# Buffering of the attention value tile in the software-pipelined first phase (macaron FFN, attention, FFN) of a hand-scheduled kernel

A Trainium2 kernel in Tile, reviewed for correctness before it was run.

## The reference

~~~python
import numpy as np
import jax
import jax.numpy as jnp
def _softmax(x, axis=-1):
    return jax.nn.softmax(x, axis=axis)
def _gelu(x):
    return jax.nn.gelu(x, approximate=True)
def _silu(x):
    return jax.nn.silu(x)
def _sigmoid(x):
    return jax.nn.sigmoid(x)
def _layernorm(x, axis=-1, eps=1e-05):
    m = jnp.mean(x, axis=axis, keepdims=True)
    v = jnp.var(x, axis=axis, keepdims=True)
    return (x - m) / jnp.sqrt(v + eps)
def _scatter_add(tgt, idx, src, axis=0):
    return tgt.at[idx].add(src)
def _segment_sum(src, seg, n):
    return jax.ops.segment_sum(src, seg, n)
kernel_name = 'mk_macaron_d2_jaxref_r8_dedac5'
def setup_inputs(seed: int=0):
    np.random.seed(seed)
    _w = jnp.asarray
    def _L0_attn_setup():
        import jax, jax.numpy as jnp
        import numpy as np
        B, S, D = (2, 256, 128)
        NH, KVH = (16, 4)
        HD = D // NH
        ROPE_BASE = 10000.0
        def rotate_half(x):
            half = x.shape[-1] // 2
            x1, x2 = (x[..., :half], x[..., half:])
            return jnp.concatenate((-x2, x1), axis=-1)
        def rope_cache(seq_len, head_dim, base, dtype):
            half = head_dim // 2
            inv_freq = 1.0 / base ** (jnp.arange(half, dtype=jnp.float32) / max(1, half))
            t = jnp.arange(seq_len, dtype=jnp.float32)
            freqs = jnp.einsum('i,j->ij', t, inv_freq)
            emb = jnp.concatenate((freqs, freqs), axis=-1)
            cos = jnp.cos(emb)[None, None].astype(dtype)
            sin = jnp.sin(emb)[None, None].astype(dtype)
            return (sin, cos)
        key = jax.random.key(seed)
        ks = jax.random.split(key, 5)
        s = 0.02
        return {'x': jax.random.normal(ks[0], (B, S, D), dtype=jnp.float32), 'Wq': jax.random.normal(ks[1], (D, D), dtype=jnp.float32) * s, 'Wk': jax.random.normal(ks[2], (D, KVH * HD), dtype=jnp.float32) * s, 'Wv': jax.random.normal(ks[3], (D, KVH * HD), dtype=jnp.float32) * s, 'Wo': jax.random.normal(ks[4], (D, D), dtype=jnp.float32) * s}
    _L0_attn_in = _L0_attn_setup()
    def _L0_ffn_setup():
        import jax, jax.numpy as jnp
        import numpy as np
        D_MODEL = 128
        M = 64
        INNER = 16
        key = jax.random.key(seed)
        ks = jax.random.split(key, 9)
        def init(k, shape, fan_in):
            bound = 1.0 / np.sqrt(fan_in)
            return jax.random.uniform(k, shape, jnp.float32, -bound, bound)
        x = jax.random.normal(ks[0], (16, 512, D_MODEL), dtype=jnp.float32)
        Win = init(ks[1], (D_MODEL, M), D_MODEL)
        bin_ = init(ks[2], (M,), D_MODEL)
        W1 = init(ks[3], (M, INNER), 1)
        b1 = init(ks[4], (M, INNER), 1)
        W2 = init(ks[5], (M, INNER), INNER)
        b2 = init(ks[6], (M,), INNER)
        Wout = init(ks[7], (M, D_MODEL), M)
        bout = init(ks[8], (D_MODEL,), M)
        return {'x': x, 'Win': Win, 'bin_': bin_, 'W1': W1, 'b1': b1, 'W2': W2, 'b2': b2, 'Wout': Wout, 'bout': bout}
    _L0_ffn_in = _L0_ffn_setup()
    def _L1_attn_setup():
        import jax, jax.numpy as jnp
        import numpy as np
        B, T, D, P, ALPHA, PR = (4, 512, 128, 64, 4, 64)
        key = jax.random.key(seed)
        ks = jax.random.split(key, 9)
        g = lambda k, shape, scale: jax.random.normal(k, shape, jnp.float32) * scale
        return {'x': jax.random.normal(ks[0], (B, T, D), jnp.float32), 'W_toP': g(ks[1], (D, P), D ** (-0.5)), 'W_U': g(ks[2], (D, P, ALPHA), D ** (-0.5)), 'W_F': g(ks[3], (D, P), D ** (-0.5)), 'W_V': g(ks[4], (P, ALPHA), 1.0), 'W_lam': g(ks[5], (P, PR), P ** (-0.5)), 'B_mat': g(ks[6], (P, PR), P ** (-0.5)), 'C_mat': g(ks[7], (PR, P), PR ** (-0.5)), 'W_fromP': g(ks[8], (P, D), P ** (-0.5))}
    _L1_attn_in = _L1_attn_setup()
    def _L1_ffn_setup():
        import jax, jax.numpy as jnp
        import numpy as np
        NUM_EXPERTS = 8
        EXPERT_CAPACITY = 2.0
        DIM = 128
        HIDDEN_DIM = 512
        key = jax.random.key(seed)
        k_x, k_g, k_w1, k_w2 = jax.random.split(key, 4)
        n, t, d, f, e = (8, 128, DIM, HIDDEN_DIM, NUM_EXPERTS)
        x = jax.random.normal(k_x, (n, t, d), dtype=jnp.float32)
        gate_w = jax.random.normal(k_g, (e, d), dtype=jnp.float32) * 0.02
        w1 = jax.random.normal(k_w1, (e, d, f), dtype=jnp.float32) * 0.02
        w2 = jax.random.normal(k_w2, (e, f, d), dtype=jnp.float32) * 0.02
        return {'x': x, 'gate_w': gate_w, 'w1': w1, 'w2': w2}
    _L1_ffn_in = _L1_ffn_setup()
    _d = {'L0_attn_x': _L0_attn_in['x'], 'L0_attn_Wq': _L0_attn_in['Wq'], 'L0_attn_Wk': _L0_attn_in['Wk'], 'L0_attn_Wv': _L0_attn_in['Wv'], 'L0_attn_Wo': _L0_attn_in['Wo'], 'L0_ffn_Win': _L0_ffn_in['Win'], 'L0_ffn_bin_': _L0_ffn_in['bin_'], 'L0_ffn_W1': _L0_ffn_in['W1'], 'L0_ffn_b1': _L0_ffn_in['b1'], 'L0_ffn_W2': _L0_ffn_in['W2'], 'L0_ffn_b2': _L0_ffn_in['b2'], 'L0_ffn_Wout': _L0_ffn_in['Wout'], 'L0_ffn_bout': _L0_ffn_in['bout'], 'L1_attn_W_toP': _L1_attn_in['W_toP'], 'L1_attn_W_U': _L1_attn_in['W_U'], 'L1_attn_W_F': _L1_attn_in['W_F'], 'L1_attn_W_V': _L1_attn_in['W_V'], 'L1_attn_W_lam': _L1_attn_in['W_lam'], 'L1_attn_B_mat': _L1_attn_in['B_mat'], 'L1_attn_C_mat': _L1_attn_in['C_mat'], 'L1_attn_W_fromP': _L1_attn_in['W_fromP'], 'L1_ffn_gate_w': _L1_ffn_in['gate_w'], 'L1_ffn_w1': _L1_ffn_in['w1'], 'L1_ffn_w2': _L1_ffn_in['w2']}
    _x0 = _d['L0_attn_x']
    _d['L0_attn_x'] = jax.random.normal(jax.random.fold_in(jax.random.key(seed), 1), (16, 512, 128), dtype=_x0.dtype)
    del _x0
    return _d
def reference(L0_attn_x, L0_attn_Wq, L0_attn_Wk, L0_attn_Wv, L0_attn_Wo, L0_ffn_Win, L0_ffn_bin_, L0_ffn_W1, L0_ffn_b1, L0_ffn_W2, L0_ffn_b2, L0_ffn_Wout, L0_ffn_bout, L1_attn_W_toP, L1_attn_W_U, L1_attn_W_F, L1_attn_W_V, L1_attn_W_lam, L1_attn_B_mat, L1_attn_C_mat, L1_attn_W_fromP, L1_ffn_gate_w, L1_ffn_w1, L1_ffn_w2):
    def _L0_attn_ref(x, Wq, Wk, Wv, Wo):
        import jax, jax.numpy as jnp
        import numpy as np
        B, S, D = (2, 256, 128)
        NH, KVH = (16, 4)
        HD = D // NH
        ROPE_BASE = 10000.0
        def rotate_half(x):
            half = x.shape[-1] // 2
            x1, x2 = (x[..., :half], x[..., half:])
            return jnp.concatenate((-x2, x1), axis=-1)
        def rope_cache(seq_len, head_dim, base, dtype):
            half = head_dim // 2
            inv_freq = 1.0 / base ** (jnp.arange(half, dtype=jnp.float32) / max(1, half))
            t = jnp.arange(seq_len, dtype=jnp.float32)
            freqs = jnp.einsum('i,j->ij', t, inv_freq)
            emb = jnp.concatenate((freqs, freqs), axis=-1)
            cos = jnp.cos(emb)[None, None].astype(dtype)
            sin = jnp.sin(emb)[None, None].astype(dtype)
            return (sin, cos)
        bsz, seq_len, _ = x.shape
        scale = HD ** (-0.5)
        q = (x @ Wq).reshape(bsz, seq_len, NH, HD).transpose(0, 2, 1, 3)
        k = (x @ Wk).reshape(bsz, seq_len, KVH, HD).transpose(0, 2, 1, 3)
        v = (x @ Wv).reshape(bsz, seq_len, KVH, HD).transpose(0, 2, 1, 3)
        sin, cos = rope_cache(seq_len, HD, ROPE_BASE, q.dtype)
        q = q * cos + rotate_half(q) * sin
        k = k * cos + rotate_half(k) * sin
        rep = NH // KVH
        k = jnp.repeat(k, rep, axis=1)
        v = jnp.repeat(v, rep, axis=1)
        att = jnp.einsum('bhqd,bhkd->bhqk', q, k) * scale
        causal = jnp.tril(jnp.ones((seq_len, seq_len), dtype=bool))
        att = jnp.where(causal, att, jnp.finfo(att.dtype).min)
        att = jax.nn.softmax(att, axis=-1)
        y = jnp.einsum('bhqk,bhkd->bhqd', att, v)
        y = y.transpose(0, 2, 1, 3).reshape(bsz, seq_len, NH * HD)
        return y @ Wo
    def _L0_ffn_ref(x, Win, bin_, W1, b1, W2, b2, Wout, bout):
        import jax, jax.numpy as jnp
        import numpy as np
        D_MODEL = 128
        M = 64
        INNER = 16
        s = jnp.einsum('btd,dm->btm', x, Win) + bin_
        h = jax.nn.relu(s[..., None] * W1 + b1)
        g = jnp.einsum('btmh,mh->btm', h, W2) + b2
        out = jnp.einsum('btm,md->btd', g, Wout) + bout
        return out
    def _L1_attn_ref(x, W_toP, W_U, W_F, W_V, W_lam, B_mat, C_mat, W_fromP):
        import jax, jax.numpy as jnp
        import numpy as np
        B, T, D, P, ALPHA, PR = (4, 512, 128, 64, 4, 64)
        pre = jnp.einsum('btd,dp->btp', x, W_toP)
        U = jnp.einsum('btd,dpa->btpa', x, W_U)
        Fg = jax.nn.sigmoid(jnp.einsum('btd,dp->btp', x, W_F))
        Y = U * W_V
        t = Y.sum(-1) + pre
        lam = jax.nn.sigmoid(jnp.einsum('btp,pr->btr', Fg, W_lam))
        u_in = jnp.einsum('btp,pr->btr', t, B_mat)
        def step(s, inp):
            l, u = inp
            s = l * s + u
            return (s, s)
        s0 = jnp.zeros((x.shape[0], PR), x.dtype)
        _, s_seq = jax.lax.scan(step, s0, (lam.transpose(1, 0, 2), u_in.transpose(1, 0, 2)))
        s_seq = s_seq.transpose(1, 0, 2)
        t_tilde = t + jnp.einsum('btr,rp->btp', s_seq, C_mat)
        h = jnp.einsum('btp,pd->btd', t_tilde, W_fromP)
        return h
    def _L1_ffn_ref(x, gate_w, w1, w2):
        import jax, jax.numpy as jnp
        import numpy as np
        NUM_EXPERTS = 8
        EXPERT_CAPACITY = 2.0
        DIM = 128
        HIDDEN_DIM = 512
        n, t, d = x.shape
        e = gate_w.shape[0]
        k = int(EXPERT_CAPACITY * t / e)
        scores = jnp.einsum('ntd,ed->nte', x, gate_w)
        probs = jax.nn.softmax(scores, axis=-1)
        g, m = jax.lax.top_k(probs.transpose(0, 2, 1), k)
        batch_idx = jnp.arange(n)[:, None, None]
        xin = x[batch_idx, m]
        h = jnp.einsum('nekd,edf->nekf', xin, w1)
        h = jax.nn.gelu(h, approximate=False)
        h = jnp.einsum('nekf,efd->nekd', h, w2)
        out_tok = g[..., None] * h
        out = jnp.zeros((n, t, d), dtype=x.dtype).at[batch_idx, m].add(out_tok)
        return out
    x = L0_attn_x
    x = x + 0.5 * _L0_ffn_ref(_layernorm(x, axis=-1), L0_ffn_Win, L0_ffn_bin_, L0_ffn_W1, L0_ffn_b1, L0_ffn_W2, L0_ffn_b2, L0_ffn_Wout, L0_ffn_bout)
    x = x + _L0_attn_ref(_layernorm(x, axis=-1), L0_attn_Wq, L0_attn_Wk, L0_attn_Wv, L0_attn_Wo)
    x = x + 0.5 * _L0_ffn_ref(_layernorm(x, axis=-1), L0_ffn_Win, L0_ffn_bin_, L0_ffn_W1, L0_ffn_b1, L0_ffn_W2, L0_ffn_b2, L0_ffn_Wout, L0_ffn_bout)
    x = x + 0.5 * _L1_ffn_ref(_layernorm(x, axis=-1), L1_ffn_gate_w, L1_ffn_w1, L1_ffn_w2)
    x = x + _L1_attn_ref(_layernorm(x, axis=-1), L1_attn_W_toP, L1_attn_W_U, L1_attn_W_F, L1_attn_W_V, L1_attn_W_lam, L1_attn_B_mat, L1_attn_C_mat, L1_attn_W_fromP)
    x = x + 0.5 * _L1_ffn_ref(_layernorm(x, axis=-1), L1_ffn_gate_w, L1_ffn_w1, L1_ffn_w2)
    return x
_drawn_inputs = setup_inputs
def setup_inputs(seed=0):
    import zlib
    import numpy as np
    out = dict(_drawn_inputs(seed))
    spreads = {}
    factors = {'L0_attn_Wq': 8.0,
     'L0_attn_Wk': 8.0,
     'L0_attn_Wv': 5.475,
     'L0_attn_Wo': 5.554,
     'L0_ffn_bin_': 6.747,
     'L1_ffn_gate_w': 8.0,
     'L1_ffn_w1': 8.0,
     'L1_ffn_w2': 8.0}
    for name, (base, spread) in spreads.items():
        noise = np.random.default_rng([zlib.crc32(name.encode()), seed]).standard_normal(out[name].shape)
        drawn = base * np.exp(spread * noise) if base else spread * noise
        out[name] = jnp.asarray(drawn.astype(out[name].dtype))
    for name, factor in factors.items():
        out[name] = (out[name] * factor).astype(out[name].dtype)
    return out
~~~

## The kernel before

This version deadlocked:

~~~text
DeadlockException: Deadlock detected!
Tile va_1426 (needed by I-1429, InstTensorCopy from kernel.py::273) is waiting for a slot of tag 'va' (without tag= or offset=, a tile's tag is its name) of pool 'p1_w2' (bufs=2); all of that tag's slots are held by va_391, va_814.
Tile ps_sc_1465 (needed by I-1466, InstMatmult from kernel.py::308) is waiting for a slot of tag 'ps_sc' (without tag= or offset=, a tile's tag is its name) of pool 'p1_sc' (bufs=2); all of that tag's slots are held by ps_sc_1438, ps_sc_1453.
If the tiles on a line above must be live at the same time, raise bufs= for their tag or give some of them another tag.
  line 655, in kernel: with _tile.TileContext(nc) as tc:
~~~

~~~python
from contextlib import ExitStack
import concourse.bass as bass
import concourse.tile as tile
from concourse import mybir
from concourse.masks import make_causal_mask, make_identity
from concourse._compat import with_exitstack
F32 = mybir.dt.float32
U32 = mybir.dt.uint32
BF16 = mybir.dt.bfloat16
AF = mybir.ActivationFunctionType
ALU = mybir.AluOpType
AX = mybir.AxisListType
P = 128
S = 512
NT = S // P
D = 128
M = 64
HALF = 8
HD = 8
NR = 4
NG = 4
NH = NR * NG
NQP = 10
MXR = 96
E = 8
F = 512
NF = F // P
CAP = 128
EPS = 1e-5
NEG = -1.0e30
@with_exitstack
def tile_macaron(
    ctx: ExitStack,
    tc: tile.TileContext,
    x_in, wq_in, wk_in, wv_in, wo_in,
    win_in, bin_in, kw1_in, kb1_in, kw2_in, kb2_in, wout_in, bout_in,
    wtop_in, wu_in, wf_in, wvv_in, wlam_in, bmat_in, cmat_in, wfrom_in,
    gate_in, mw1_in, mw2_in,
    rope_in, rows_in,
    out,
):
    nc = tc.nc
    B = x_in.shape[0]
    PSUM = bass.MemoryType.PSUM
    const = ctx.enter_context(tc.tile_pool(name="const", bufs=1))
    x = []
    for b in range(B):
        xt = const.tile([P, NT, D], F32, name=f"x{b}")
        nc.sync.dma_start(out=xt, in_=x_in[b].rearrange("(c p) d -> p c d", p=P))
        x.append(xt)
    xnd = [tc.dram_tile([S, D], F32, name=f"xnd{b}") for b in range(B)]
    ident = const.tile([P, P], F32, name="ident")
    make_identity(nc, ident)
    mhalf = const.tile([P, NT], F32, name="mhalf")
    nc.gpsimd.memset(mhalf, -0.5)
    gate_sb = const.tile([E, D], F32, name="gate_sb")
    nc.scalar.dma_start(out=gate_sb, in_=gate_in)
    gateT = const.tile([D, E], F32, name="gateT")
    scores = const.tile([P, NT, B, E], F32, name="scores")
    probs = const.tile([P, NT, B * E], F32, name="probs")
    tokT = const.tile([CAP, B * E], F32, name="tokT")
    tokI = const.tile([CAP, B * E], U32, name="tokI")
    gainT = const.tile([CAP, B * E], F32, name="gainT")
    def layernorm(small, xt, dst):
        st = small.tile([P, NT, 6], F32, name="ln_st")
        mv = small.tile([P, NT, 2], F32, name="ln_mv")
        for c in range(NT):
            nc.vector.bn_stats(out=st[:, c, :], in_=xt[:, c, :])
        for c in range(NT):
            nc.vector.bn_aggr(out=mv[:, c, :], in_=st[:, c, :])
        ve = small.tile([P, NT], F32, name="ln_ve")
        nc.vector.tensor_scalar_add(ve, mv[:, :, 1], EPS)
        rstd = small.tile([P, NT], F32, name="ln_rstd")
        nc.gpsimd.tensor_tensor(rstd, ve, mhalf, ALU.pow)
        for c in range(NT):
            nc.vector.tensor_scalar(
                dst[:, c, :], xt[:, c, :], mv[:, c, 0:1], rstd[:, c : c + 1],
                ALU.subtract, ALU.mult,
            )
    def transposed(psum, tag, src, dst, copy):
        ps = psum.tile([P, NT, P], F32, name="ps_t", tag=tag)
        for c in range(NT):
            nc.tensor.transpose(ps[:, c, :], src[:, c, :], ident)
        copy(dst, ps.rearrange("p c q -> p (c q)"))
    def gate_scores(psum, tag, xnT, b):
        ps = psum.tile([P, NT, E], F32, name="ps_g", tag=tag)
        for c in range(NT):
            nc.tensor.matmul(ps[:, c, :], lhsT=xnT[:, bass.ts(c, P)], rhs=gateT, start=True, stop=True)
        nc.vector.tensor_copy(scores[:, :, b, :], ps)
    with ExitStack() as ph:
        cst = ph.enter_context(tc.tile_pool(name="p1_const", bufs=1))
        small = ph.enter_context(tc.tile_pool(name="p1_small", bufs=4))
        w2p = ph.enter_context(tc.tile_pool(name="p1_w2", bufs=2))
        w1p = ph.enter_context(tc.tile_pool(name="p1_w1", bufs=1))
        hp = ph.enter_context(tc.tile_pool(name="p1_h", bufs=4))
        ptp = ph.enter_context(tc.tile_pool(name="p1_pt", bufs=2))
        mm = ph.enter_context(tc.tile_pool(name="p1_mm", bufs=2, space=PSUM))
        avp = ph.enter_context(tc.tile_pool(name="p1_av", bufs=1, space=PSUM))
        kap = ph.enter_context(tc.tile_pool(name="p1_ka", bufs=1, space=PSUM))
        scp = ph.enter_context(tc.tile_pool(name="p1_sc", bufs=2, space=PSUM))
        stp = ph.enter_context(tc.tile_pool(name="p1_st", bufs=2, space=PSUM))
        win = cst.tile([D, 2, M], F32, name="win")
        binc = cst.tile([P, 1], F32, name="binc")
        kw1 = cst.tile([P, HALF], F32, name="kw1")
        kb1 = cst.tile([P, HALF], F32, name="kb1")
        kw2 = cst.tile([P, HALF], F32, name="kw2")
        for a in range(2):
            rows = slice(a * M, (a + 1) * M)
            cols = slice(a * HALF, (a + 1) * HALF)
            nc.scalar.dma_start(out=win[:, a, :], in_=win_in)
            nc.scalar.dma_start(out=binc[rows, :], in_=bin_in.unsqueeze(1))
            nc.scalar.dma_start(out=kw1[rows, :], in_=kw1_in[:, cols])
            nc.scalar.dma_start(out=kb1[rows, :], in_=kb1_in[:, cols])
            nc.scalar.dma_start(out=kw2[rows, :], in_=kw2_in[:, cols])
        kb2 = cst.tile([M, 1], F32, name="kb2")
        nc.scalar.dma_start(out=kb2, in_=kb2_in.unsqueeze(1))
        wout = cst.tile([P, D], F32, name="wout")
        for a in range(2):
            nc.scalar.dma_start(out=wout[a * M : (a + 1) * M, :], in_=wout_in)
        bout = cst.tile([1, D], F32, name="bout")
        nc.scalar.dma_start(out=bout, in_=bout_in.unsqueeze(0))
        rbias = cst.tile([P, HALF], F32, name="rbias")
        nc.vector.scalar_tensor_tensor(rbias, in0=kw1, scalar=binc, in1=kb1, op0=ALU.mult, op1=ALU.add)
        w2w = cst.tile([P, HALF, D], F32, name="w2w")
        for u in range(HALF):
            nc.vector.tensor_scalar(w2w[:, u, :], wout, kw2[:, u : u + 1], 0.5, ALU.mult, ALU.mult)
        ones = cst.tile([1, P], F32, name="ones1")
        nc.gpsimd.memset(ones, 1.0)
        kcr = cst.tile([1, D], F32, name="kcr")
        kcst = cst.tile([P, NT, D], F32, name="kcst")
        KR = NR * HD
        wq = cst.tile([D, NH, HD], F32, name="wq")
        nc.scalar.dma_start(out=wq, in_=wq_in.rearrange("k (h d) -> k h d", d=HD))
        wk = cst.tile([D, 2, NR, HD], F32, name="wk")
        nc.scalar.dma_start(out=wk[:, 0, :, :], in_=wk_in.rearrange("k (h d) -> k h d", d=HD))
        wv = cst.tile([D, KR], F32, name="wv")
        nc.scalar.dma_start(out=wv, in_=wv_in)
        wo = cst.tile([D, D], F32, name="wo")
        nc.scalar.dma_start(out=wo, in_=wo_in)
        rope = cst.tile([P, 2, S], F32, name="rope")
        nc.scalar.dma_start(out=rope, in_=rope_in)
        hh = HD // 2
        wqr = cst.tile([D, NH, HD], F32, name="wqr")
        nc.vector.tensor_copy(wqr[:, :, 0:hh], wq[:, :, hh:HD])
        nc.vector.tensor_copy(wqr[:, :, hh:HD], wq[:, :, 0:hh])
        nc.vector.tensor_copy(wk[:, 1, :, 0:hh], wk[:, 0, :, hh:HD])
        nc.vector.tensor_copy(wk[:, 1, :, hh:HD], wk[:, 0, :, 0:hh])
        identb = cst.tile([P, P], BF16, name="identb")
        make_identity(nc, identb)
        causal = cst.tile([P, P], BF16, name="causal")
        make_causal_mask(nc, causal, NEG)
        QP, KP = [], []
        for i in range(NQP):
            t = cst.tile([P, NG, S], BF16, name=f"qp{i}")
            nc.gpsimd.memset(t[MXR - 32 : MXR, :, :], 0.0)
            QP.append(t)
        for i in range(3):
            t = cst.tile([P, NR, S], BF16, name=f"kp{i}")
            nc.vector.memset(t[MXR - 32 : MXR, :, :], 0.0)
            nc.vector.memset(t[MXR : MXR + 3, :, :], 1.0)
            KP.append(t)
        ROWS = slice(0, MXR + 3)
        def packed(b):
            return [QP[(NR * b + r) % NQP] for r in range(NR)], KP[b % 3]
        psg = mm.tile([D, E], F32, name="ps_gate", tag="mm")
        nc.tensor.transpose(psg, gate_sb, ident[0:E, 0:E])
        nc.vector.tensor_copy(gateT, psg)
        psc = mm.tile([1, D], F32, name="ps_kc", tag="mm")
        nc.tensor.matmul(psc, lhsT=kb2, rhs=wout[0:M, :], start=True, stop=True)
        nc.vector.tensor_add(kcr, psc, bout)
        psc = mm.tile([P, D], F32, name="ps_kc2", tag="mm")
        nc.tensor.matmul(psc, lhsT=ones, rhs=kcr, start=True, stop=True)
        for c in range(NT):
            nc.vector.tensor_scalar_mul(kcst[:, c, :], psc, 0.5)
        def norm(xt):
            st = small.tile([P, NT, 6], F32, name="ln_st")
            mv = small.tile([P, NT, 2], F32, name="ln_mv")
            for c in range(NT):
                nc.vector.bn_stats(out=st[:, c, :], in_=xt[:, c, :])
            yield
            for c in range(NT):
                nc.vector.bn_aggr(out=mv[:, c, :], in_=st[:, c, :])
            rstd = small.tile([P, NT], F32, name="ln_rstd")
            nc.vector.tensor_scalar_add(rstd, mv[:, :, 1], EPS)
            nc.gpsimd.tensor_tensor(rstd, rstd, mhalf, ALU.pow)
            yield
            yield
            xl = w2p.tile([P, NT, D], F32, name="kan_x")
            for c in range(NT):
                nc.vector.tensor_scalar(xl[:, c, :], xt[:, c, :], mv[:, c, 0:1], rstd[:, c : c + 1],
                                        ALU.subtract, ALU.mult)
            yield
            yield
            xT = yield from turned(xl, "kan_xT", w2p)
            return xl, xT
        def turned(src, name, pool):
            ps = mm.tile([P, NT, P], F32, name="ps_t", tag="mm")
            for c in range(NT):
                nc.tensor.transpose(ps[:, c, :], src[:, c, :], ident)
            yield
            dst = pool.tile([P, S], F32, name=name)
            nc.scalar.copy(dst, ps.rearrange("p c q -> p (c q)"))
            yield
            return dst
        def kan(b):
            _, xT = yield from norm(x[b])
            nc.gpsimd.tensor_tensor(x[b], x[b], kcst, ALU.add)
            ps = mm.tile([P, S], F32, name="ps_s", tag="mm")
            nc.tensor.matmul(ps, lhsT=win.rearrange("d a m -> d (a m)"), rhs=xT, start=True, stop=True)
            yield
            sk = w2p.tile([P, S], F32, name="kan_s")
            nc.scalar.copy(sk, ps)
            yield
            po = kap.tile([P, NT, D], F32, name="ps_ko")
            for u in range(HALF):
                h = hp.tile([P, S], F32, name="kan_h")
                nc.scalar.activation(h, sk, AF.Relu, bias=rbias[:, u : u + 1], scale=kw1[:, u : u + 1])
                yield
                for c in range(NT):
                    nc.tensor.matmul(po[:, c, :], lhsT=h[:, bass.ts(c, P)], rhs=w2w[:, u, :],
                                     start=(u == 0 and c == 0), stop=(u == HALF - 1), skip_group_check=True)
                yield
            nc.vector.tensor_add(x[b], po, x[b])
            yield
        def parts(src, r, dst, copies):
            copies(dst[:, 0, :], src)
            yield
            nc.gpsimd.tensor_tensor(r, src, dst[:, 0, :], ALU.subtract)
            yield
            copies(dst[:, 1, :], r)
            yield
            nc.gpsimd.tensor_tensor(dst[:, 2, :], r, dst[:, 1, :], ALU.subtract)
            yield
        def pack(to, scr, rows, first):
            for i in range(3):
                for j in range(3):
                    w = scr[i if first else j][rows]
                    k = (i * 3 + j) * HD
                    nc.sync.dma_start(out=to[k : k + HD, :, :], in_=w.rearrange("(h d) t -> d h t", d=HD))
        def attn_in(b, st):
            _, xT = yield from norm(x[b])
            pk = mm.tile([2 * KR, S], F32, name="ps_pk", tag="mm")
            nc.tensor.matmul(pk, lhsT=wk.rearrange("k w h d -> k (w h d)"), rhs=xT, start=True, stop=True)
            yield
            ka = w1p.tile([KR, S], F32, name="rope_ka")
            nc.vector.tensor_mul(ka, pk[0:KR, :], rope[0:KR, 0, :])
            kb = w1p.tile([KR, S], F32, name="rope_kb")
            nc.vector.tensor_mul(kb, pk[KR : 2 * KR, :], rope[KR : 2 * KR, 1, :])
            pa = mm.tile([P, S], F32, name="ps_pa", tag="mm")
            nc.tensor.matmul(pa, lhsT=wq.rearrange("k h d -> k (h d)"), rhs=xT, start=True, stop=True)
            yield
            k = w1p.tile([KR, S], F32, name="k")
            nc.gpsimd.tensor_tensor(k, ka, kb, ALU.add)
            ta = w1p.tile([P, S], F32, name="rope_a")
            nc.vector.tensor_mul(ta, pa, rope[:, 0, :])
            pb = mm.tile([P, S], F32, name="ps_pb", tag="mm")
            nc.tensor.matmul(pb, lhsT=wqr.rearrange("k h d -> k (h d)"), rhs=xT, start=True, stop=True)
            yield
            tb = w1p.tile([P, S], F32, name="rope_b")
            nc.vector.tensor_mul(tb, pb, rope[:, 1, :])
            pv = mm.tile([P, NT, KR], F32, name="ps_v", tag="mm")
            for c in range(NT):
                nc.tensor.matmul(pv[:, c, :], lhsT=xT[:, bass.ts(c, P)], rhs=wv, start=True, stop=True)
            yield
            q = w1p.tile([P, S], F32, name="q")
            nc.gpsimd.tensor_tensor(q, ta, tb, ALU.add)
            kpart = w1p.tile([KR, 3, S], BF16, name="kpart")
            kp_steps = parts(k, ka, kpart, nc.gpsimd.tensor_copy)
            step(kp_steps)
            va = w2p.tile([P, NT, NR, 32], F32, name="va")
            nc.gpsimd.memset(va[:, :, :, HD:32], 0.0)
            nc.gpsimd.memset(va[:, :, :, HD : HD + 1], 1.0)
            nc.vector.tensor_copy(va[:, :, :, 0:HD], pv.rearrange("p c (r d) -> p c r d", d=HD))
            st["va"] = va
            yield
            qpart = w1p.tile([P, 3, S], BF16, name="qpart")
            qp_steps = parts(q, ta, qpart, nc.scalar.copy)
            while step(qp_steps):
                step(kp_steps)
                yield
            run(kp_steps)
            qp, kp = packed(b)
            scr = tc.dram_tile([3, KR, S], BF16, name=f"ks{b}")
            nc.sync.dma_start(out=scr.rearrange("i p t -> p i t"), in_=kpart)
            pack(kp, scr, slice(0, KR), False)
            scr = tc.dram_tile([3, P, S], BF16, name=f"qs{b}")
            nc.sync.dma_start(out=scr.rearrange("i p t -> p i t"), in_=qpart)
            for r in range(NR):
                while taken[0] < NR * b + r - NQP + 1:
                    yield
                pack(qp[r], scr, slice(32 * r, 32 * r + 32), True)
            yield
        def stage_in(b, st):
            yield from kan(b)
            yield from attn_in(b, st)
        BANKS = [(3, (0,)), (3, (1,)), (3, (2,)), (3, (3,)), (2, (0,)), (2, (1,)), (2, (2,)), (2, (3,)),
                 (1, (0, 1)), (1, (2, 3)), (0, (0, 1, 2, 3))]
        def in_bank(ps, gs):
            return ps.rearrange("p (u w) -> p u w", w=S // len(gs))
        def maxima(b, st):
            qp, kp = packed(b)
            for half in range(2):
                mneg = w2p.tile([P, NT, NH // 2], F32, name="mneg")
                for r in (2 * half, 2 * half + 1):
                    for c, gs in BANKS:
                        n = (c + 1) * P
                        v = in_bank(scp.tile([P, S], F32, name="ps_sc"), gs)
                        nc.tensor.matmul(v[:, :, n - P : n], lhsT=identb,
                                         rhs=causal.unsqueeze(1).to_broadcast([P, len(gs), P]),
                                         start=True, stop=False, skip_group_check=True)
                        for u, g in enumerate(gs):
                            nc.tensor.matmul(v[:, u, 0:n], lhsT=qp[r][0 : 9 * HD, g, bass.ts(c, P)],
                                             rhs=kp[0 : 9 * HD, r, 0:n],
                                             start=False, stop=(u == len(gs) - 1), skip_group_check=True)
                        h = (r % 2) * NG + gs[0]
                        nc.vector.tensor_reduce(mneg[:, c, h : h + len(gs)], v[:, :, 0:n], AX.X, ALU.max, negate=True)
                        yield
                max_rows(b, half, mneg)
        def max_rows(b, half, mneg):
            H2 = NH // 2
            ms = w2p.tile([P, NT, 3, H2], BF16, name="ms")
            r = w2p.tile([P, NT, H2], F32, name="ms_r")
            nc.vector.tensor_copy(ms[:, :, 0, :], mneg)
            nc.vector.tensor_sub(r, mneg, ms[:, :, 0, :])
            nc.vector.tensor_copy(ms[:, :, 1, :], r)
            nc.vector.tensor_sub(ms[:, :, 2, :], r, ms[:, :, 1, :])
            pm = mm.tile([3 * H2, NT, P], BF16, name="ps_m", tag="mm")
            for c in range(NT):
                nc.tensor.transpose(pm[:, c, :], ms[:, c, :, :].rearrange("p i h -> p (i h)"), identb)
            mr = w2p.tile([3 * H2, S], BF16, name="mr")
            nc.vector.tensor_copy(mr, pm.rearrange("p c q -> p (c q)"))
            scr = tc.dram_tile([3, H2, S], BF16, name=f"ms{b}_{half}")
            nc.sync.dma_start(out=scr.rearrange("i h t -> (i h) t"), in_=mr)
            for k in range(2):
                nc.sync.dma_start(out=packed(b)[0][2 * half + k][MXR : MXR + 3, :, :],
                                  in_=scr[:, k * NG : (k + 1) * NG, :])
        OFF = [0, 512, 896, 1152]
        def weights(b, st):
            qp, kp = packed(b)
            st["pt"] = {}
            for r in range(NR):
                pt = ptp.tile([P, NG, 1280], F32, name="pt")
                st["pt"][r] = pt
                for c, gs in BANKS:
                    c = NT - 1 - c
                    n = S - c * P
                    v = in_bank(stp.tile([P, S], F32, name="ps_st"), gs)
                    for u, g in enumerate(gs):
                        nc.tensor.matmul(v[:, u, 0:n], lhsT=kp[ROWS, r, bass.ts(c, P)],
                                         rhs=qp[r][ROWS, g, c * P : S], start=True, stop=True)
                    o = pt[:, gs[0] : gs[0] + len(gs), OFF[c] : OFF[c] + n]
                    nc.scalar.activation(o, v[:, :, 0:n], AF.Exp, scale=HD ** -0.5)
                    dg = o[:, :, 0:P]
                    nc.gpsimd.affine_select(out=dg, in_=dg, compare_op=ALU.is_ge, fill=0.0, base=0,
                                            pattern=[[0, len(gs)], [1, P]], channel_multiplier=-1)
                    if c == NT - 1:
                        taken[0] = NR * b + r + 1
                    yield
        def outputs(b, st, r):
            pt, va, y = st["pt"].pop(r), st["va"], st["y"]
            yield
            yield
            po = avp.tile([P, S], F32, name="ps_av")
            for c in range(NT):
                n = S - c * P
                for g in range(NG):
                    nc.tensor.matmul(po[32 * g : 32 * g + 32, c * P : S], lhsT=va[:, c, r, :],
                                     rhs=pt[:, g, OFF[c] : OFF[c] + n], start=(c == 0), stop=(c == NT - 1))
                yield
            oT = w2p.tile([P, NT, P], F32, name="oT")
            nc.scalar.copy(oT.rearrange("p c q -> p (c q)"), po)
            yield
            pq = mm.tile([P, NT, NG, 32], F32, name="ps_oq", tag="mm")
            for c in range(NT):
                nc.tensor.transpose(pq[:, c, :, :].rearrange("p r w -> p (r w)"), oT[:, c, :], ident)
            yield
            rd = small.tile([P, NT, NG, 1], F32, name="rden")
            nc.vector.reciprocal(rd, pq[:, :, :, HD : HD + 1])
            nc.vector.tensor_mul(y[:, :, r, :, :], pq[:, :, :, 0:HD], rd.to_broadcast([P, NT, NG, HD]))
            yield
        def stage_out(b, st):
            yT = yield from turned(st["y"].rearrange("p c r g d -> p c (r g d)"), "yT", w1p)
            po = mm.tile([P, NT, D], F32, name="ps_o", tag="mm")
            for c in range(NT):
                nc.tensor.matmul(po[:, c, :], lhsT=yT[:, bass.ts(c, P)], rhs=wo, start=True, stop=True)
            yield
            nc.vector.tensor_add(x[b], po, x[b])
            yield
            yield from kan(b)
            xn, xT = yield from norm(x[b])
            nc.sync.dma_start(out=xnd[b].rearrange("(c p) d -> p c d", p=P), in_=xn)
            ps = mm.tile([P, NT, E], F32, name="ps_g", tag="mm")
            for c in range(NT):
                nc.tensor.matmul(ps[:, c, :], lhsT=xT[:, bass.ts(c, P)], rhs=gateT, start=True, stop=True)
            yield
            nc.vector.tensor_copy(scores[:, :, b, :], ps)
            yield
        def step(g):
            return g is not None and next(g, g) is not g
        def run(g):
            while step(g):
                pass
        ph.enter_context(tc.manual_schedule(engines={
            mybir.EngineType.PE, mybir.EngineType.Activation, mybir.EngineType.DVE, mybir.EngineType.Pool}))
        taken = [0]
        sts = [dict() for _ in range(B)]
        run(stage_in(0, sts[0]))
        run(maxima(0, sts[0]))
        run(stage_in(1, sts[1]))
        sides = []
        def turn():
            sides[:] = [g for g in sides if step(g)]
        for b in range(B):
            sts[b]["y"] = w2p.tile([P, NT, NR, NG, HD], F32, name="y")
            wts = weights(b, sts[b])
            mxs = maxima(b + 1, sts[b + 1]) if b + 1 < B else None
            if b + 2 < B:
                sides.append(stage_in(b + 2, sts[b + 2]))
                into = sides[-1]
            for i in range(NR * len(BANKS)):
                step(wts)
                step(mxs)
                if i % len(BANKS) == 0 and i:
                    sides.append(outputs(b, sts[b], i // len(BANKS) - 1))
                if i == 13 and b > 0:
                    sides.append(stage_out(b - 1, sts[b - 1]))
                turn()
            run(mxs)
            sides.append(outputs(b, sts[b], NR - 1))
            while b + 2 < B and into in sides:
                turn()
        sides.append(stage_out(B - 1, sts[B - 1]))
        while sides:
            turn()
    wexp = ctx.enter_context(tc.tile_pool(name="wexp", bufs=1))
    mw1 = wexp.tile([D, E, F], F32, name="mw1")
    mw2 = wexp.tile([P, E, NF, D], F32, name="mw2")
    for e in range(E):
        nc.scalar.dma_start(out=mw1[:, e, :], in_=mw1_in[e])
        nc.sync.dma_start(out=mw2[:, e, :, :], in_=mw2_in[e].rearrange("(c p) d -> p c d", p=P))
    def experts(last):
        with ExitStack() as ph:
            cst = ph.enter_context(tc.tile_pool(name="moe_const", bufs=1))
            gp = ph.enter_context(tc.tile_pool(name="moe_g", bufs=3))
            wp = ph.enter_context(tc.tile_pool(name="moe_w", bufs=2))
            hp = ph.enter_context(tc.tile_pool(name="moe_h", bufs=3))
            mm = ph.enter_context(tc.tile_pool(name="moe_mm", bufs=2, space=PSUM))
            php = ph.enter_context(tc.tile_pool(name="moe_ph", bufs=2, space=PSUM))
            pyp = ph.enter_context(tc.tile_pool(name="moe_py", bufs=2, space=PSUM))
            pacc = ph.enter_context(tc.tile_pool(name="moe_acc", bufs=2, space=PSUM))
            iota = cst.tile([P, S], F32, name="iota")
            nc.gpsimd.iota(iota, pattern=[[1, S]], base=0, channel_multiplier=0,
                           allow_small_or_imprecise_dtypes=True)
            mx = cst.tile([P, NT * B], F32, name="mx")
            sc3 = scores.rearrange("p c b e -> p (c b) e")
            pr3 = probs.rearrange("p c (b e) -> p (c b) e", e=E)
            nc.vector.tensor_reduce(mx, sc3, AX.X, ALU.max)
            nc.vector.tensor_sub(pr3, sc3, mx.unsqueeze(2).to_broadcast([P, NT * B, E]))
            nc.scalar.activation(pr3, pr3, AF.Exp)
            sm = cst.tile([P, NT * B], F32, name="sm")
            nc.vector.tensor_reduce(sm, pr3, AX.X, ALU.add)
            rs = cst.tile([P, NT * B], F32, name="rs")
            nc.vector.reciprocal(rs, sm)
            nc.vector.tensor_mul(pr3, pr3, rs.unsqueeze(2).to_broadcast([P, NT * B, E]))
            wk = cst.tile([P, S], F32, name="wk")
            transposed(mm, "mm", probs, wk, nc.vector.tensor_copy)
            gain = cst.tile([P, CAP], F32, name="gain")
            tok = cst.tile([P, CAP], U32, name="tok")
            for i in range(CAP // 8):
                m8 = gain[:, bass.ts(i, 8)]
                nc.vector.max(out=m8, in_=wk)
                nc.vector.max_index(tok[:, bass.ts(i, 8)], m8, wk)
                nc.vector.match_replace(out=wk, in_to_replace=m8, in_values=wk, imm_value=-1.0)
            tokf = cst.tile([P, CAP], F32, name="tokf")
            nc.vector.tensor_copy(tokf, tok)
            ps = mm.tile([P, 2, P], F32, name="ps_r", tag="mm")
            nc.tensor.transpose(ps[:, 0, :], tokf, ident)
            nc.tensor.transpose(ps[:, 1, :], gain, ident)
            nc.vector.tensor_copy(tokT, ps[:, 0, :])
            nc.vector.tensor_copy(tokI, ps[:, 0, :])
            nc.vector.tensor_scalar_mul(gainT, ps[:, 1, :], 0.5)
            def fetch(b):
                xg = gp.tile([CAP, E, D], F32, name="xg")
                for e in range(E):
                    n = b * E + e
                    nc.gpsimd.indirect_dma_start(
                        out=xg[:, e, :], out_offset=None, in_=xnd[b],
                        in_offset=bass.IndirectOffsetOnAxis(ap=tokI[:, n : n + 1], axis=0),
                    )
                return xg
            def dispatch(b, xg):
                xinT = wp.tile([D, E, CAP], F32, name="xinT")
                for half in range(2):
                    copy = nc.vector.tensor_copy if half else nc.scalar.copy
                    sl = slice(half * 4, half * 4 + 4)
                    transposed(mm, "mm", xg[:, sl, :], xinT[:, sl, :].rearrange("d e j -> d (e j)"), copy)
                return xinT
            def mlp(b, xinT):
                acc = pacc.tile([P, NT, D], F32, name="acc")
                hs, ys = {}, {}
                for step in range(E + 2):
                    if step < E:
                        e = step
                        pst = php.tile([P, NF, CAP], F32, name="ps_h")
                        for f in range(NF):
                            nc.tensor.matmul(pst[:, f, :], lhsT=mw1[:, e, bass.ts(f, P)],
                                             rhs=xinT[:, e, :], start=True, stop=True)
                        h = hp.tile([P, NF, CAP], F32, name="h")
                        nc.scalar.activation(h, pst, AF.Gelu)
                        hs[e] = h
                    if 1 <= step <= E:
                        e = step - 1
                        n = b * E + e
                        sel = hp.tile([CAP, S], F32, name="sel")
                        nc.vector.tensor_scalar(sel, iota, tokT[:, n : n + 1], None, ALU.is_equal)
                        h = hs.pop(e)
                        py = pyp.tile([CAP, D], F32, name="ps_y")
                        for f in range(NF):
                            nc.tensor.matmul(py, lhsT=h[:, f, :], rhs=mw2[:, e, f, :],
                                             start=(f == 0), stop=(f == NF - 1))
                        ye = hp.tile([CAP, D], F32, name="ye")
                        nc.vector.tensor_scalar_mul(ye, py, gainT[:, n : n + 1])
                        ys[e] = ye, sel
                    if step >= 2:
                        e = step - 2
                        ye, sel = ys.pop(e)
                        for c in range(NT):
                            nc.tensor.matmul(acc[:, c, :], lhsT=sel[:, bass.ts(c, P)], rhs=ye,
                                             start=(e == 0 and c == 0), stop=(e == E - 1),
                                             skip_group_check=True)
                nc.vector.tensor_add(x[b], acc, x[b])
                if last:
                    nc.sync.dma_start(out=out[b].rearrange("(c p) d -> p c d", p=P), in_=x[b])
            xgs = [fetch(0), fetch(1)]
            ready = dispatch(0, xgs.pop(0))
            for b in range(B):
                now = ready
                if b + 2 < B:
                    xgs.append(fetch(b + 2))
                if b + 1 < B:
                    ready = dispatch(b + 1, xgs.pop(0))
                mlp(b, now)
    experts(last=False)
    with ExitStack() as ph:
        cst = ph.enter_context(tc.tile_pool(name="ssm_const", bufs=1))
        small = ph.enter_context(tc.tile_pool(name="ssm_small", bufs=4))
        wp = ph.enter_context(tc.tile_pool(name="ssm_w", bufs=3))
        mm = ph.enter_context(tc.tile_pool(name="ssm_mm", bufs=8, space=PSUM))
        wu = cst.tile([D, M, 4], F32, name="wu")
        nc.scalar.dma_start(out=wu, in_=wu_in)
        wvb = cst.tile([D, M, 4], F32, name="wvb")
        nc.sync.dma_start(out=wvb.rearrange("p m a -> p (m a)"),
                          in_=wvv_in.rearrange("m a -> (m a)").partition_broadcast(P))
        weff = cst.tile([D, M], F32, name="weff")
        nc.scalar.dma_start(out=weff, in_=wtop_in)
        wf = cst.tile([D, M], F32, name="wf")
        nc.scalar.dma_start(out=wf, in_=wf_in)
        blocks = []
        for name, src in (("wlam", wlam_in), ("bmat", bmat_in), ("cmat", cmat_in)):
            t = cst.tile([P, P], F32, name=name)
            nc.gpsimd.memset(t, 0.0)
            for a in range(2):
                nc.sync.dma_start(out=t[a * M : (a + 1) * M, a * M : (a + 1) * M], in_=src)
            blocks.append(t)
        wlam, bmat, cmat = blocks
        wfrom = cst.tile([P, D], F32, name="wfrom")
        for a in range(2):
            nc.scalar.dma_start(out=wfrom[a * M : (a + 1) * M, :], in_=wfrom_in)
        nc.vector.tensor_mul(wu, wu, wvb)
        ws = cst.tile([D, M], F32, name="ws")
        nc.vector.tensor_reduce(ws, wu, AX.X, ALU.add)
        nc.vector.tensor_add(weff, weff, ws)
        for pair in range(B // 2):
            pt = mm.tile([P, S], F32, name="ps_t2", tag="mm")
            pf = mm.tile([P, S], F32, name="ps_f", tag="mm")
            for a in range(2):
                b = 2 * pair + a
                xl = wp.tile([P, NT, D], F32, name="xl")
                layernorm(small, x[b], xl)
                xT = wp.tile([D, S], F32, name="xT")
                transposed(mm, "mm", xl, xT, nc.scalar.copy)
                rows = slice(a * M, (a + 1) * M)
                nc.tensor.matmul(pt[rows, :], lhsT=weff, rhs=xT, start=True, stop=True)
                nc.tensor.matmul(pf[rows, :], lhsT=wf, rhs=xT, start=True, stop=True)
            t = wp.tile([P, S], F32, name="t")
            nc.vector.tensor_copy(t, pt)
            fg = wp.tile([P, S], F32, name="fg")
            nc.scalar.activation(fg, pf, AF.Sigmoid)
            pl = mm.tile([P, S], F32, name="ps_l", tag="mm")
            nc.tensor.matmul(pl, lhsT=wlam, rhs=fg, start=True, stop=True)
            lam = wp.tile([P, S], F32, name="lam")
            nc.scalar.activation(lam, pl, AF.Sigmoid)
            pu = mm.tile([P, S], F32, name="ps_u", tag="mm")
            nc.tensor.matmul(pu, lhsT=bmat, rhs=t, start=True, stop=True)
            s = wp.tile([P, S], F32, name="s")
            nc.vector.tensor_tensor_scan(s, lam, pu, 0.0, ALU.mult, ALU.add)
            pc = mm.tile([P, S], F32, name="ps_c2", tag="mm")
            nc.tensor.matmul(pc, lhsT=cmat, rhs=s, start=True, stop=True)
            tt = wp.tile([P, S], F32, name="tt")
            nc.vector.tensor_add(tt, pc, t)
            for a in range(2):
                b = 2 * pair + a
                rows = slice(a * M, (a + 1) * M)
                po = mm.tile([P, NT, D], F32, name="ps_h2", tag="mm")
                for c in range(NT):
                    nc.tensor.matmul(po[:, c, :], lhsT=tt[rows, bass.ts(c, P)], rhs=wfrom[rows, :],
                                     start=True, stop=True)
                nc.vector.tensor_add(x[b], po, x[b])
                xn = wp.tile([P, NT, D], F32, name="xl")
                layernorm(small, x[b], xn)
                nc.sync.dma_start(out=xnd[b].rearrange("(c p) d -> p c d", p=P), in_=xn)
                xT = wp.tile([D, S], F32, name="xT")
                transposed(mm, "mm", xn, xT, nc.scalar.copy)
                gate_scores(mm, "mm", xT, b)
    experts(last=True)
_INS = [
    "L0_attn_x", "L0_attn_Wq", "L0_attn_Wk", "L0_attn_Wv", "L0_attn_Wo",
    "L0_ffn_Win", "L0_ffn_bin_", "L0_ffn_W1", "L0_ffn_b1", "L0_ffn_W2", "L0_ffn_b2",
    "L0_ffn_Wout", "L0_ffn_bout",
    "L1_attn_W_toP", "L1_attn_W_U", "L1_attn_W_F", "L1_attn_W_V", "L1_attn_W_lam",
    "L1_attn_B_mat", "L1_attn_C_mat", "L1_attn_W_fromP",
    "L1_ffn_gate_w", "L1_ffn_w1", "L1_ffn_w2",
]
_OUTS = [((16, 512, 128), "float32")]
def _constants():
    import numpy as np
    f = np.float32
    half = HD // 2
    inv = (f(1.0) / np.power(f(10000.0), np.arange(half, dtype=f) / f(half))).astype(f)
    fr = (np.arange(S, dtype=f)[None, :] * inv[:, None]).astype(f)
    cos, sin = np.cos(fr).astype(f), np.sin(fr).astype(f)
    d = np.arange(P) % HD
    rope = np.stack([cos[d % half], np.where((d < half)[:, None], -sin[d % half], sin[d % half])], axis=1)
    w = np.arange(P) % 32
    rows = np.stack(
        [w // 8 == g for g in range(NG)] + [w < 16, w == 16, w >= 16, w == 0], axis=1
    )
    return {"rope": np.ascontiguousarray(rope, dtype=f), "rows": np.ascontiguousarray(rows.astype(f))}
def kernel(**inputs):
    import numpy as _np
    import concourse.bacc as _bacc
    import concourse.tile as _tile
    from concourse import mybir as _mybir
    from concourse.bass_utils import run_bass_kernel_spmd as _run
    nc = _bacc.Bacc("TRN2", target_bir_lowering=False, num_devices=1)
    given = {name: _np.ascontiguousarray(inputs[name]) for name in _INS}
    given.update(_constants())
    arrays, args = {}, []
    for name, a in given.items():
        arrays[f"in_{name}_dram"] = a
        args.append(nc.dram_tensor(f"in_{name}_dram", a.shape, _mybir.dt.from_np(a.dtype), kind="ExternalInput").ap())
    for i, (shape, dtype) in enumerate(_OUTS):
        dt = _mybir.dt.from_np(_np.dtype(dtype))
        args.append(nc.dram_tensor(f"out_{i}_dram", shape, dt, kind="ExternalOutput").ap())
    with _tile.TileContext(nc) as tc:
        tile_macaron(tc, *args)
    r = _run(nc, [arrays], core_ids=[0])
    got = tuple(r.results[0][f"out_{i}_dram"] for i in range(len(_OUTS)))
    return got[0]
~~~

## The change

The first phase interleaves score weights of batch b, row maxima of batch b+1 and input projections of batch b+2 in a fixed program order on PE, Activation, DVE and Pool. The value tile `va` of three batches is live at once under that pipeline, so two slots could not hold it and the build reported a deadlock. The change moves `va` out of the two-slot work pool into its own pool `p1_va` with three slots, leaving everything else in place.

~~~diff
--- before.py
+++ after.py
@@ -91,8 +91,9 @@
         cst = ph.enter_context(tc.tile_pool(name="p1_const", bufs=1))
         small = ph.enter_context(tc.tile_pool(name="p1_small", bufs=4))
         w2p = ph.enter_context(tc.tile_pool(name="p1_w2", bufs=2))
         w1p = ph.enter_context(tc.tile_pool(name="p1_w1", bufs=1))
+        vap = ph.enter_context(tc.tile_pool(name="p1_va", bufs=3))
         hp = ph.enter_context(tc.tile_pool(name="p1_h", bufs=4))
         ptp = ph.enter_context(tc.tile_pool(name="p1_pt", bufs=2))
         mm = ph.enter_context(tc.tile_pool(name="p1_mm", bufs=2, space=PSUM))
         avp = ph.enter_context(tc.tile_pool(name="p1_av", bufs=1, space=PSUM))
@@ -266,9 +267,9 @@
             nc.gpsimd.tensor_tensor(q, ta, tb, ALU.add)
             kpart = w1p.tile([KR, 3, S], BF16, name="kpart")
             kp_steps = parts(k, ka, kpart, nc.gpsimd.tensor_copy)
             step(kp_steps)
-            va = w2p.tile([P, NT, NR, 32], F32, name="va")
+            va = vap.tile([P, NT, NR, 32], F32, name="va")
             nc.gpsimd.memset(va[:, :, :, HD:32], 0.0)
             nc.gpsimd.memset(va[:, :, :, HD : HD + 1], 1.0)
             nc.vector.tensor_copy(va[:, :, :, 0:HD], pv.rearrange("p c (r d) -> p c r d", d=HD))
             st["va"] = va
~~~

## The check

The check is the build for the chip, then a run in the instruction-level simulator with its race detector on. The run must end, and the outputs must be finite and agree with the reference within bounds. The ways it can end:

A. it passes
B. a data race: two accesses to the same memory (SBUF, PSUM or DRAM) that nothing orders, a PSUM bank conflict among them
C. a semaphore race: a wait that different increments can meet, or an increment or clear that is not ordered with a wait and can change what the wait sees
D. deadlock or hang: instructions wait on each other for ever, whether the build finds the cycle, the simulator stops, or the run times out
E. NaN or inf turns up in an output or on the way
F. wrong values: finite, but they differ from the reference by more than the check allows
G. a read of memory that was never written or still holds another tile's data, or an access out of bounds
H. the build refuses the kernel: no space, an operand or instruction that the hardware rules do not allow, or a check of the builder such as low-precision accumulation
I. the chip stops the program with an error

## The review, before the run

**Slots of `va`.** `stage_in(b+2)` writes `va` at its 38th step, which is i=37 of loop b. At that point `va` of b is being read and `va` of b+1 is waiting, so three are live. The fourth needs `va` of b-1. Its last reader is `outputs(b-1, 3)`, steps 3 to 6, which is i=2..5 of loop b. Three slots suffice. The `ps_sc` line of the old message followed from DVE being stuck behind the `va` copy.

**SBUF space.** Bytes per partition:
- const 39488, p1_const 68672, small 896, w2 23424, w1 20480
- va 6144, h 8192, pt 40960

The total is 208256. The Trainium skill's SBUF page gives about 208 KiB usable (212992), so it fits. PSUM uses 2+1+1+2+2 = 8 banks.

**Other slot cycles in steady state.** With in-order engines, a third `mm` tile held across a turn would block PE ahead of the next weights matmul. Tiles held after iteration i of loop b are:
- `stage_out(b-2)`: 4, 6
- `outputs(b-1,3)`: 7
- `stage_in(b+2)`: 5, 7, 31, 33–36
- `stage_out(b-1)`: 13, 15, 22, 24
- `outputs(b,0..2)`: 18, 29, 40

At most two are held. At i=7 the `ps_g` copy is emitted before `ps_oq` and `ps_s` are taken. `ps_m` opens and closes within one step.

`ps_ko` (one slot) is held i=10..25 by `stage_in` and 27..42 by `stage_out`. `ps_av` is read four iterations after its first write, and its next write is at least seven later. `pt` of r is last read at 11(r+1)+5, before r+2 writes at 11(r+2). `kan_x`, `kan_xT`, `kan_s`, `oT`, `mneg` and the one-slot `w1p` tags also close in time.

**QP ring.** Ten tiles serve three batches. Rows r=2,3 of batch b+2 reuse indices 4b and 4b+1. The guard `while taken[0] < NR * b + r - NQP + 1` emits the pack only after those weights. At i=42 `taken` is 4b+3, so `stage_in` finishes at i=43. Rows 72–95 are zeroed and 96–98 are filled by `max_rows` or the memset to 1.0, so `ROWS` is fully written.

**PSUM groups.** `ps_ko` starts only at u=0, c=0, and later columns overwrite on clear bits. `ps_av` starts at c=0 over all 512 columns per quadrant. `ps_sc` starts with the mask, then accumulates. These are sound.

**The drain after the last batch.** This deserves the least trust. For b < 15, `stage_out(b)` joins at i=13 of loop b+1. By then `outputs(b,3)`, which starts at i=0 of that loop, has written its part of `y` at step 9 (i=8).

For b=15 there is no next loop. The code appends `outputs(b, sts[b], NR - 1)`, skips `while b + 2 < B and into in sides`, then immediately runs `sides.append(stage_out(B - 1, sts[B - 1]))`. Both generators take their first step in the same `turn()`.

The first step of `outputs` does nothing but pop `pt` and yield. The first step of `stage_out` calls `turned(st["y"].rearrange("p c r g d -> p c (r g d)"), ...)`, which at once emits transposes of all 128 columns for every c. The columns of r=3 (96..127) are written by `nc.vector.tensor_mul(y[:, :, r, :, :], ...)` eight turns later.

Tile takes dependencies from code order. The late write therefore becomes a write after a read, and nothing makes the transposes wait for it. Tag `y` has two slots, so batch 15 sits where batch 13's `y` was. Its r=3 bytes still belong to that earlier tile when PE reads them. The simulator refuses such a read, as I understand it; without that check batch 15 would get the stale heads of batch 13. The deadlock came at build time, so the earlier version never reached this point in simulation.

**Numerics.** The three-way bf16 split, the RoPE sign table and the head order (r g d) against `wo` match the reference.

Chances: A 5%, B 2%, C 1%, D 6%, E 2%, F 5%, G 76%, H 2%, I 1%.

Forecast: G

## The result

The version gave wrong values.

~~~text
output 0 (16, 512, 128): relative error 1.531e-01 (under 2e-2 is asked for); farthest at (15, 393, 79): -14.696697235107422 for 2.32170033454895
~~~

## The repair

A later version passed the same check. Against the failing version:

~~~diff
--- before.py
+++ after.py
@@ -430,6 +430,8 @@
             sides.append(outputs(b, sts[b], NR - 1))
             while b + 2 < B and into in sides:
                 turn()
+        while sides:
+            turn()
         sides.append(stage_out(B - 1, sts[B - 1]))
         while sides:
             turn()
~~~

## Why

**The fault.** The tail of the first phase queues the output stage of the last batch beside the step that still has to fill its input. For b = 15 the loop body ends with

`sides.append(outputs(b, sts[b], NR - 1))`

The next test, `while b + 2 < B and into in sides`, is false because 17 < 16 fails. The code after the loop then runs `sides.append(stage_out(B - 1, sts[B - 1]))`. Both generators therefore take their first step in the same `turn()`.

**Order of events.** Count the steps of `outputs`:
- Steps 1 and 2 emit no instruction.
- Steps 3 to 6 issue the matmuls for c = 0..3.
- Step 7 copies `oT`, and step 8 transposes it.
- Step 9 runs `nc.vector.tensor_mul(y[:, :, r, :, :], ...)`.

So the r = 3 part of `y`, columns 96..127 of each token chunk, is emitted in the ninth turn of the drain. The first step of `stage_out` is the first step of `turned(st["y"]...)`. It transposes all 128 columns for every c, and it is emitted in the first turn.

Tile derives dependencies from code order. The transposes wait for the r = 0, 1 and 2 writes, which precede them: `outputs(15, 2)` enters at i = 33 and writes at i = 41. The r = 3 write comes later in code, so it can only be ordered after the read. That pair is ordered, only the wrong way round, which fits the absence of any race report.

**From there to the message.** The transposes pick up 32 columns of old data. The matmul with `wo` mixes all 128 columns, so every token of `x[15]` should be wrong. Later LayerNorms, gate scores and the top-k choice can enlarge the error.

Nothing carries it to another batch. The token choice is per batch and expert, and the matrices of the scan are block-diagonal (`nc.gpsimd.memset(t, 0.0)` and two diagonal blocks). The farthest element, (15, 393, 79), lies in batch 15, as this predicts. The message does not list errors for other batches.

**Why the other batches are right.** For b < 15, `stage_out(b)` joins at i = 13 of loop b+1. `outputs(b, 3)` has written by i = 8 of that loop.

**The repair.** The two added lines, `while sides:` and `turn()`, empty `sides` before `stage_out(B - 1, ...)` is appended. `outputs(15, 3)` is then fully emitted, its `tensor_mul` precedes the transposes in code, and Tile sees a true read after write. This cures the fault, and the later version passed. The lines also finish `stage_out(14)` first, which correctness does not need: that stage works on another batch.

The `va` pool of the earlier change has nothing to do with this fault. It did its own job, since this version built and ran to the end where the previous one deadlocked.

**Not settled.** The run does not show whose data was read. `y` has two slots. `stage_out(14)` reads batch 14's tile at i = 13 of loop 15, and batch 15 first writes its own at i = 19, so either slot may be free by then. Finite results speak against never-written bytes, which the simulator fills with NaN. Why the checker for bytes of an earlier tile stayed silent is not shown.

## On a chip

Yes. The emitted order puts the transposes of `y` before the write of its r = 3 part, and no wait makes them later, so a chip would also compute batch 15 from stale head columns and would probably report no error. This rests on the code; no chip run is shown.

## The review in hindsight

The review named the cause and its place, the drain after the last batch, but chose G where the result is F. The step that went wrong is "Its r=3 bytes still belong to that earlier tile when PE reads them. The simulator refuses such a read".

It assumed that the simulator refuses every such read; here it did not. By i = 41 of loop 15, the r = 0, 1 and 2 writes of `outputs` had written their own parts of batch 15's `y`. The read was of the current tile, in a part not yet rewritten; why the checker stayed silent is not shown. The 5% for F was too little next to 76% for G.

The review did state the other outcome: "without that check batch 15 would get the stale heads of batch 13". Naming batch 13 goes further than the run shows.

The deciding work was sound: the step count, the comparison of i = 8 with i = 13 for earlier batches, and the remark that the late write becomes a write after a read.

## What to carry to other kernels

In a software pipeline built from generators, check the drain separately: the steady-state loop may keep a producer ahead of its consumer by a fixed number of turns that the tail no longer provides. Tile orders accesses by code order, so a consumer emitted before its producer becomes a clean write after read that the race detector has no reason to report. When part of a reused tile is read before it is rewritten, do not count on a checker to stop it; here the run ended with finite, wrong values in the last batch.
